# A change to a kernel

A Trainium2 kernel in Tile. Each change is traced through the code before it is run; then its result is given, and at the end why.

## The inputs

From the reference program:

~~~python
kernel_name = 'mk_conv_attn_hybrid_d2_conv_nchw128_f0d9c6'
~~~

The reference program's inputs, by name, type and shape:

~~~text
x: float32 [4, 128, 64, 64]
L0_conv_Wq: float32 [64, 128]
L0_conv_sq: float32 [64]
L0_conv_bq: float32 [64]
L0_conv_Wk: float32 [64, 128]
L0_conv_sk: float32 [64]
L0_conv_bk: float32 [64]
L0_conv_Wvg: float32 [256, 128]
L0_conv_svg: float32 [256]
L0_conv_bvg: float32 [256]
L0_conv_Wp: float32 [128, 128]
L0_conv_sp: float32 [128]
L0_conv_bp: float32 [128]
L1_attn_W: float32 [128, 128]
L1_attn_b: float32 [128]
L1_ffn_W: float32 [128, 128]
L1_ffn_V: float32 [128, 128]
L1_ffn_gamma: float32 [128]
L1_ffn_beta: float32 [128]
~~~

## The kernel

This version passes the check below. Parts that the changes do not touch are left out, as marked.

~~~python
# ... lines 1 to 5 stand in the diff
from concourse.masks import make_identity
from concourse._compat import with_exitstack
F32 = mybir.dt.float32
I32 = mybir.dt.int32
AF = mybir.ActivationFunctionType
ALU = mybir.AluOpType
AX = mybir.AxisListType
PSUM = bass.MemoryType.PSUM
DRAM = bass.MemoryType.DRAM
P = 128
B, C, N = 4, 128, 4096
DQ = 64
SCALE = DQ ** -0.5
GROUP = 4
NT = N // P
EPS_GN, EPS_LN, EPS_BN = 1e-5, 1e-5, 1e-5
QB = 512
NB = N // QB
NQ = QB // P
PAIRS = NT // 2
LAG = 2
SHIFT = 48.0
L, W = 32, 12
G = N // L
GB = QB // L
DEN_LO, DEN_HI = 2.0**-60, 2.0**100
TOL = 2.0**-18
SQ, BQ, SK, BK, SG, BG, GAMMA, BETA = range(8)
@with_exitstack
def conv_attn_hybrid_kernel(
    ctx: ExitStack,
    tc: tile.TileContext,
    x: bass.AP,
    wts: bass.AP,
    cols: bass.AP,
    rows: bass.AP,
    out: bass.AP,
):
# ... lines 44 to 49 stand in the diff
    wx_d = dram.tile([B, C, N], F32, name="wx_d")
    w = const.tile([P, 8 * P], F32, name="w")
    nc.sync.dma_start(w, wts)
    w_q, w_k, w_v, w_g, w_p, w_a, w_f, v_t = (w[:, bass.ts(i, P)] for i in range(8))
    par = const.tile([P, 8], F32, name="par")
    nc.sync.dma_start(par, cols)
    bpc = const.tile([P, 1], F32, name="bpc")
    nc.sync.dma_start(bpc, rows[3:4, :].rearrange("a p -> p a"))
    bc = const.tile([P, 4, P], F32, name="bc")
    for i in range(4):
        nc.sync.dma_start(bc[:, i, :], rows[i, :].partition_broadcast(P))
    def col(i):
        return par[:, i : i + 1]
    ident = const.tile([P, P], F32, name="ident")
    make_identity(nc, ident)
    gavg = const.tile([P, P], F32, name="gavg")
    nc.gpsimd.memset(gavg, 1.0 / GROUP)
    gview = gavg.rearrange("p (g c) -> p g c", c=GROUP)
# ... lines 68 to 71 left out
    nc.gpsimd.affine_select(
        out=gview, in_=gview, compare_op=ALU.is_ge, fill=0.0, base=GROUP - 1,
        pattern=[[GROUP, P // GROUP], [0, GROUP]], channel_multiplier=-1,
    )
    mhalf = const.tile([P, NQ], F32, name="mhalf")
    nc.gpsimd.memset(mhalf, -0.5)
    ones = const.tile([P, 1], F32, name="ones")
# ... lines 79 to 97 stand in the diff
        bad = const.tile([1, 1], I32, name="bad")
        n_ok = ps.tile([1, 1], F32, tag="f", name="n_ok")
        nc.tensor.matmul(n_ok, lhsT=par_ok[:, 0:1], rhs=ones, start=True, stop=True)
        nc.vector.tensor_scalar(bad, n_ok, P - 0.5, None, ALU.is_lt)
    again = nc.values_load(bad[0:1, 0:1], min_val=0, max_val=1, skip_runtime_bounds_check_because="a comparison gives 0 or 1")
    with tc.If(again > 0):
        general(
            tc, x, out, t2_d, wx_d,
            (w_q, w_k, w_vs, w_g, w_ps, w_a, w_f, v_t),
# ... lines 107 to 136 stand in the diff
                nonlocal o
                n, p, e, acc = fifo.popleft()
                if p == 0:
                    o = None
                o = weigh(o, n, p, e)
                if p == PAIRS - 1:
                    finish(n, o, acc)
# ... lines 144 to 158 stand in the diff
                        acc = accp.tile([P, 2, QB], F32, tag="acc", name="acc", bufs=2)
                        nc.vector.tensor_tensor(acc, first, e, ALU.add)
                    else:
                        nc.vector.tensor_tensor(acc, acc, e, ALU.add)
                    fifo.append((n, p, e, acc))
                    if len(fifo) > LAG:
# ... lines 165 to 171 stand in the diff
        def denominators(acc, at, rinv):
            nc.vector.tensor_tensor(acc[:, 0, :], acc[:, 0, :], acc[:, 1, :], ALU.add)
            m = ps_m.tile([P, NQ], F32, tag="m", name="md")
            for j in range(NQ):
                nc.tensor.matmul(
                    m[:, j : j + 1], lhsT=acc[:, 0, bass.ts(j, P)], rhs=ones,
                    start=True, stop=True,
# ... lines 179 to 182 left out
        def move(blocks, dst):
            nonlocal n_moves
            d = work.tile([P, 4, NQ, 32], F32, tag="d", name="d", bufs=2)
            nc.vector.transpose(d.rearrange("q a j i -> q j a i"), blocks)
            via = turn_d[n_moves % len(turn_d)]
# ... lines 188 to 192 left out
        def layernorm(src, dst):
            mv = stat.tile([P, NQ, 2], F32, tag="mv", name="mv")
            rstd = stat.tile([P, NQ], F32, tag="rstd", name="rstd")
            for j in range(NQ):
                s6 = stat.tile([P, 6], F32, tag="s6", name="s6")
                nc.vector.bn_stats(s6, src[j])
                nc.vector.bn_aggr(mv[:, j, :], s6)
            inv_sqrt(rstd, mv[:, :, 1], EPS_LN)
            for j in range(NQ):
                nc.vector.tensor_scalar(
                    dst[j], src[j], mv[:, j, 0:1], rstd[:, j : j + 1],
                    ALU.subtract, ALU.mult,
                )
        def tiles(t):
# ... lines 207 to 280 stand in the diff
                r = bass.ts(half, DQ)
                return k[r, bass.ts(p, P)], q[r, bass.ts(n, QB)]
            def weigh(o, n, p, e):
                if o is None:
                    o = [ps_o.tile([P, QB], F32, tag="o", name=f"o{r}") for r in range(2)]
                for h in range(2):
                    for r in range(2):
# ... lines 288 to 293 left out
            def finish(n, o, acc):
                cs, ts = bass.ts(n, QB), bass.ts(n, NQ)
                og = work.tile([P, QB], F32, tag="og", name="og")
                nc.scalar.copy(og, o[1])
                nc.vector.tensor_tensor(og, o[0], og, ALU.add)
                nc.vector.tensor_tensor(og, og, gate[:, cs], ALU.mult)
                rinv = stat.tile([P, NQ], F32, tag="rinv", name="rinv")
                xb = work.tile([P, QB], F32, tag="xb", name="xb")
                t = work.tile([P, 4, NQ, 32], F32, tag="t", name="t", bufs=2)
                yt = work.tile([P, 4, NQ, 32], F32, tag="h2", name="yt")
                ht = work.tile([P, 4, NQ, 32], F32, tag="th", name="ht")
                nc.sync.dma_start(xb, x[b, :, cs])
                nc.gpsimd.tensor_scalar(xb, xb, bpc, None, ALU.add)
                def sums():
                    denominators(acc, b * NT + n * NQ, rinv)
                    move(xb.rearrange("c (j f k) -> c j f k", j=NQ, f=4), t)
                def projection():
                    m = ps_m.tile([P, QB], F32, tag="m", name="mt")
                    nc.tensor.matmul(m, lhsT=wt["ps"], rhs=og, start=True, stop=True)
                    move(m.rearrange("c (j f k) -> c j f k", j=NQ, f=4), yt)
                def tokens():
                    for j in range(NQ):
                        nc.vector.scalar_tensor_tensor(
                            t[:, :, j, :], yt[:, :, j, :], rinv[:, j : j + 1], t[:, :, j, :],
                            ALU.mult, ALU.add,
                        )
                    nc.sync.dma_start(t_d[b, n], t)
                    layernorm(tiles(t), quarters(h[:, ts, :]))
                    move(h[:, ts, :].rearrange("q j (p i) -> q j p i", p=4), ht)
                def queries():
                    m = ps_m.tile([P, QB], F32, tag="m", name="mq")
                    nc.tensor.matmul(
# ... lines 326 to 344 stand in the diff
                    nc.tensor.matmul(
                        o, lhsT=h[:, NQ * a + 2 * i + half, :], rhs=e[:, half, :],
                        start=(a == n and i == 0 and half == 0),
# ... lines 348 to 354 stand in the diff
                for j in range(NQ):
                    nc.tensor.matmul(
                        ot, lhsT=h[:, NQ * n + j, :],
                        rhs=t[:, :, j, :, :].rearrange("q p k j -> q k p j"),
                        start=(j == 0), stop=(j == NQ - 1),
                    )
                nc.vector.tensor_reduce(
# ... lines 362 to 379 stand in the diff
                rinv = stat.tile([P, NQ], F32, tag="rinv", name="rinv")
                t = work.tile([P, 4, NQ, 32], F32, tag="t", name="t1", bufs=2)
                h2 = work.tile([P, NQ, C], F32, tag="h2", name="h2")
                th = work.tile([P, QB], F32, tag="th", name="th")
                t1 = work.tile([P, NQ, C], F32, tag="og", name="t1b")
                nc.sync.dma_start(t, t_d[b, n])
                def tokens():
                    at = (B + b) * NT + n * NQ
                    den = den_all[:, at : at + NQ]
                    nc.vector.tensor_reduce(den, slots[:, bass.ts(n, NQ), :], AX.X, ALU.add)
                    nc.vector.reciprocal(rinv, den)
                    m = ps_m.tile([P, NQ, P], F32, tag="m", name="mt")
                    for j in range(NQ):
                        nc.tensor.transpose(m[:, j, :], oacc[:, n, bass.ts(j, P)], ident)
                    for j in range(NQ):
                        nc.vector.scalar_tensor_tensor(
                            t1[:, j, :].rearrange("q (p i) -> q p i", p=4),
                            m[:, j, :].rearrange("q (p i) -> q p i", p=4), rinv[:, j : j + 1],
                            t[:, :, j, :], ALU.mult, ALU.add,
                        )
                    layernorm(quarters(t1), quarters(h2))
                def result():
                    m = ps_m.tile([P, QB], F32, tag="m", name="mr")
                    for j in range(NQ):
                        nc.tensor.transpose(m[:, bass.ts(j, P)], t1[:, j, :], ident)
                    t2 = work.tile([P, QB], F32, tag="xb", name="t2")
                    nc.scalar.copy(t2, m)
                    nc.sync.dma_start(t2_d[b, :, cs], t2)
                def turn():
                    m = ps_m.tile([P, QB], F32, tag="m", name="mh")
                    for j in range(NQ):
                        nc.tensor.transpose(m[:, bass.ts(j, P)], h2[:, j, :], ident)
                    nc.scalar.copy(th, m)
                def inputs():
# ... lines 414 to 431 stand in the diff
                        e = ep.tile([P, 2, QB], F32, tag="e", name="e")
                        for half in range(2):
                            at = NQ * a + 2 * i + half
                            nc.tensor.matmul(
                                ps[:, half, :], lhsT=qt[:, bass.ts(at, P)],
                                rhs=qt[:, bass.ts(n, QB)], start=True, stop=True,
                            )
                        for half in range(2):
                            at = NQ * a + 2 * i + half
                            nc.scalar.activation(
                                e[:, half, :], ps[:, half, :], AF.Exp, bias=shift,
                                accum_out=slots[:, at, n : n + 1],
# ... lines 444 to 449 left out
                        if o is None:
                            o = ps_o.tile([P, QB], F32, tag="o", name="o")
                        fifo.append((n, a, i, e, o))
                        clock += 1
                        if len(fifo) > LAG:
                            direct()
                            if a == n and i == 0:
# ... lines 457 to 464 stand in the diff
                                nc.sync.dma_start(
                                    t[bass.ts(f, 32), p], d[bass.ts(p, 32), f]
                                )
# ... lines 468 to 484 stand in the diff
    with ExitStack() as st:
        scan = st.enter_context(tc.tile_pool(name="scan", bufs=1))
        ps_r = st.enter_context(tc.tile_pool(name="ps_r", bufs=1, space=PSUM))
        t2 = scan.tile([P, B, N], F32, name="t2s")
        for b in range(B):
            nc.sync.dma_start(t2[:, b, :], t2_d[b])
        y = scan.tile([P, L // 2, B, G, 2], F32, name="y")
        state = scan.tile([P, B, G + 1], F32, name="state")
        nc.gpsimd.memset(state[:, :, 0:1], 0.0)
        HB = B // 2
        banks = [[ps_r.tile([P, 512], F32, tag=f"r{s}{i}", name="ps_r") for i in range(3)] for s in range(2)]
        for s in range(2):
            for i in range(3):
                nc.tensor.matmul(
                    banks[s][i][:, : HB * G], lhsT=ident, rhs=wxs[:, 0, :HB, :, 0],
                    start=True, stop=True, skip_group_check=True,
                )
        mv = scan.tile([P, 2], F32, name="bn_mv")
        nc.vector.bn_aggr(mv, bn_st.rearrange("p a b -> p (a b)"))
        gain = scan.tile([P, 1], F32, name="gain")
        inv_sqrt(gain, mv[:, 1:2], EPS_BN)
        nc.vector.tensor_mul(gain, gain, col(GAMMA))
        bias = scan.tile([P, 1], F32, name="bias")
        nc.vector.tensor_mul(bias, mv[:, 0:1], gain)
        nc.vector.tensor_sub(bias, col(BETA), bias)
        halves = [slice(s * HB, (s + 1) * HB) for s in range(2)]
        steps = list(range(L - W, L)) + list(range(L))
        def bank(k, s):
            return banks[s][k % 3][:, : HB * G].rearrange("p (b g) -> p b g", g=G)
        def at(tile_, i, bs):
            return tile_[:, i // 2, bs, :, i % 2]
        def preload(k):
            if k < len(steps):
                for s, bs in enumerate(halves):
                    nc.vector.tensor_scalar(bank(k, s), at(wxs, steps[k], bs), gain, None, ALU.mult)
        todo: deque = deque()
        preload(1)
        preload(2)
        for k, i in enumerate(steps):
            for s, bs in enumerate(halves):
                dst = state[:, bs, 1:] if k == W - 1 else at(y, i, bs)
                if k == 0:
                    nc.scalar.activation(dst, at(wxs, i, bs), AF.Sigmoid, bias=bias, scale=gain)
                    continue
                before = state[:, bs, :G] if k == W else at(y, i - 1, bs)
                nc.tensor.matmul(
                    bank(k, s), lhsT=wt["vt"], rhs=before, start=False, stop=True,
                    skip_group_check=True,
                )
                nc.scalar.activation(dst, bank(k, s), AF.Sigmoid, bias=bias)
            if k > 0:
                preload(k + 2)
            if k >= W:
                todo.extend((i - 3, b) for b in range(B) if i % 4 == 3)
                for j in range(len(todo) if i == L - 1 else min(1, len(todo))):
                    i0, b = todo.popleft()
                    to = t2[:, b, :].rearrange("p (g i s) -> p g i s", i=L // 2, s=2)
                    to = to[:, :, i0 // 2 : i0 // 2 + 2, :]
                    nc.vector.tensor_tensor(
                        to, to, y[:, i0 // 2 : i0 // 2 + 2, b, :, :].rearrange("p i g s -> p g i s"),
                        ALU.add,
                    )
                    if i0 == L - 4:
                        nc.sync.dma_start(out[b], t2[:, b, :])
        gap = scan.tile([P, B, G - 1], F32, name="gap")
        nc.vector.tensor_sub(gap, state[:, :, 1:G], at(y, L - 1, slice(0, B))[:, :, : G - 1])
        nc.vector.tensor_mul(gap, gap, gap)
        nc.vector.tensor_scalar(gap, gap, TOL * TOL, None, ALU.is_le)
        nc.vector.tensor_reduce(par_ok[:, 2:3], gap, AX.XY, ALU.min)
        nc.vector.tensor_mul(par_ok[:, 0:1], par_ok[:, 1:2], par_ok[:, 2:3])
    keep_ctx.close()
def general(tc, x, out, t2_d, wx_d, weights, col, par, bc, ident, gavg, inv_sqrt):
    nc = tc.nc
    w_q, w_k, w_vs, w_g, w_ps, w_a, w_f, v_t = weights
    QB = 256
    NQ = QB // P
    NB = N // QB
    KC = 1024
    NC = N // KC
    CS = 256
    LS = 128
    ctx = ExitStack()
    keep = ctx.enter_context(tc.tile_pool(name="gkeep", bufs=1))
    bn_st = keep.tile([P, B * NB, 6], F32, name="gbn_st")
    with ExitStack() as st:
        big = st.enter_context(tc.tile_pool(name="g_big", bufs=1))
        pp = st.enter_context(tc.tile_pool(name="g_pp", bufs=14))
        ptp = st.enter_context(tc.tile_pool(name="g_ptp", bufs=3))
        work = st.enter_context(tc.tile_pool(name="g_work", bufs=2))
        stat = st.enter_context(tc.tile_pool(name="g_stat", bufs=8))
        ps_s = st.enter_context(tc.tile_pool(name="g_ps_s", bufs=2, space=PSUM))
        ps_t = st.enter_context(tc.tile_pool(name="g_ps_t", bufs=2, space=PSUM))
        ps_o = st.enter_context(tc.tile_pool(name="g_ps_o", bufs=1, space=PSUM))
        ps_m = st.enter_context(tc.tile_pool(name="g_ps_m", bufs=1, space=PSUM))
        pending: deque = deque()
        def pop():
            if pending:
                pending.popleft()()
        def flush():
            while pending:
                pop()
        def attention(score_mm, scale, v, key_tile, finish):
            def scores(n, s):
                mx = stat.tile([P, NC], F32, tag="mx", name="mx")
                ls = stat.tile([P, NC], F32, tag="ls", name="ls")
                chunks = []
                for c in range(NC):
                    ps = ps_s.tile([P, 2, 512], F32, tag="s", name="ps")
                    for half in range(2):
                        lhsT, rhs = score_mm(n * NQ + s, c, half)
                        nc.tensor.matmul(ps[:, half, :], lhsT=lhsT, rhs=rhs, start=True, stop=True)
                    p = pp.tile([P, KC], F32, tag="p", name="p")
                    nc.vector.tensor_scalar(
                        p, ps.rearrange("p a b -> p (a b)"), scale, None, ALU.mult, ALU.max,
                        accum_out=mx[:, c : c + 1],
                    )
                    chunks.append(p)
                    pop()
                nmax = stat.tile([P, 1], F32, tag="nmax", name="nmax")
                nc.vector.tensor_reduce(nmax, mx, AX.X, ALU.max, negate=True)
                for c in range(NC):
                    nc.scalar.activation(
                        chunks[c], chunks[c], AF.Exp, bias=nmax, accum_out=ls[:, c : c + 1]
                    )
                rinv = stat.tile([P, 1], F32, tag="rinv", name="rinv")
                nc.vector.tensor_reduce(rinv, ls, AX.X, ALU.add)
                nc.vector.reciprocal(rinv, rinv)
                return chunks, rinv
            def weigh(o, probs, s, alone):
                pairs = [(c, j) for c in (2 * s, 2 * s + 1) for j in range(0, KC // P, 2)]
                ready: deque = deque()
                def products():
                    c, j, pt = ready.popleft()
# ... lines 618 to 623 left out
                for m, (c, j) in enumerate(pairs):
                    tp = ps_t.tile([P, 2, QB], F32, tag="t", name="tp")
                    for i in range(2):
                        for q in range(NQ):
                            nc.tensor.transpose(
                                tp[:, i, bass.ts(q, P)], probs[q][c][:, bass.ts(j + i, P)], ident
# ... lines 630 to 635 left out
                    ready.append((c, j, pt))
# ... lines 637 to 655 left out
        def layernorm(src, dst):
            mv = stat.tile([P, NQ, 2], F32, tag="mv", name="mv")
            rstd = stat.tile([P, NQ], F32, tag="rstd", name="rstd")
            for j in range(NQ):
                s6 = stat.tile([P, 6], F32, tag="s6", name="s6")
# ... lines 661 to 668 left out
        def group_norm(b):
            xb = big.tile([P, N], F32, tag="x", name="xb")
            for i in range(2):
                nc.sync.dma_start(xb[:, bass.ts(i, N // 2)], x[b, :, bass.ts(i, N // 2)])
            xg = big.tile([P, N], F32, tag="xg", name="xg")
            mv = stat.tile([P, 2], F32, tag="gmv", name="gmv")
            dev = stat.tile([P, 3], F32, tag="gdev", name="gdev")
            def stats():
                s6 = stat.tile([P, 8, 6], F32, tag="gs6", name="gs6", bufs=1)
                for i in range(8):
                    nc.vector.bn_stats(s6[:, i, :], xb[:, bass.ts(i, 512)])
                nc.vector.bn_aggr(mv, s6.rearrange("p a b -> p (a b)"))
            def mean():
                m = ps_m.tile([P, 1], F32, tag="m", name="gm")
                nc.tensor.matmul(m, lhsT=gavg, rhs=mv[:, 0:1], start=True, stop=True)
                nc.vector.tensor_copy(dev[:, 0:1], m)
                nc.vector.tensor_sub(dev[:, 1:2], mv[:, 0:1], dev[:, 0:1])
                nc.vector.scalar_tensor_tensor(
                    dev[:, 1:2], dev[:, 1:2], dev[:, 1:2], mv[:, 1:2], ALU.mult, ALU.add
                )
            def normalise():
                m = ps_m.tile([P, 1], F32, tag="m", name="gv")
                nc.tensor.matmul(m, lhsT=gavg, rhs=dev[:, 1:2], start=True, stop=True)
                nc.vector.tensor_copy(dev[:, 2:3], m)
                inv_sqrt(dev[:, 2:3], dev[:, 2:3], EPS_GN)
                nc.vector.tensor_scalar(
                    xg, xb, dev[:, 0:1], dev[:, 2:3], ALU.subtract, ALU.mult
                )
            return xb, xg, [stats, mean, normalise]
        def project(xg):
            q = big.tile([P, N], F32, tag="q", name="q")
            k = big.tile([P, N // 2], F32, tag="k", name="k")
            v = big.tile([P, NT, P], F32, tag="v", name="v")
            for ch in range(N // 512):
                cs = bass.ts(ch, 512)
                ps = ps_s.tile([P, 2, 512], F32, tag="s", name="pqk")
                nc.tensor.matmul(ps[:, 0, :], lhsT=w_q, rhs=xg[:, cs], start=True, stop=True)
                nc.tensor.matmul(ps[:, 1, :], lhsT=w_k, rhs=xg[:, cs], start=True, stop=True)
                nc.vector.tensor_scalar(
                    q[:, cs], ps[:, 0, :], col(SQ), col(BQ), ALU.mult, ALU.add
                )
                h = slice(0, DQ) if ch < 4 else slice(DQ, P)
                nc.vector.tensor_scalar(
                    k[h, bass.ts(ch % 4, 512)], ps[h, 1, :], par[h, SK : SK + 1],
                    par[h, BK : BK + 1], ALU.mult, ALU.add,
                )
                pv = ps_s.tile([P, 2, 512], F32, tag="s", name="pvg")
                for i in range(4):
                    nc.tensor.matmul(
                        pv[:, 0, bass.ts(i, P)], lhsT=xg[:, bass.ts(4 * ch + i, P)], rhs=w_vs,
                        start=True, stop=True,
                    )
                nc.tensor.matmul(pv[:, 1, :], lhsT=w_g, rhs=xg[:, cs], start=True, stop=True)
                vc = v[:, bass.ts(ch, 4), :]
                nc.vector.tensor_tensor(
                    vc, pv[:, 0, :].rearrange("p (i c) -> p i c", c=P),
                    bc[:, 1:2, :].to_broadcast([P, 4, P]), ALU.add,
                )
                nc.scalar.activation(vc, vc, AF.Sigmoid)
                nc.scalar.activation(
                    xg[:, cs], pv[:, 1, :], AF.Sigmoid, bias=col(BG), scale=col(SG)
                )
                pop()
            return q, k, v
        def layer0(xb, gate, q, k, v):
            t = big.tile([P, NT, C], F32, tag="t", name="t")
            h = big.tile([P, NT, C], F32, tag="h", name="h")
            qt = big.tile([P, N], F32, tag="qt", name="qt")
            def score_mm(i, c, half):
# ... lines 738 to 741 left out
            def finish(n, o, rinv):
                cs, ts = bass.ts(n, QB), bass.ts(n, NQ)
                og = work.tile([P, QB], F32, tag="og", name="og")
                nc.vector.tensor_tensor(og, o, gate[:, cs], ALU.mult)
                def tokens():
                    m = ps_m.tile([P, 2 * NQ, P], F32, tag="m", name="mt")
                    for j in range(NQ):
                        nc.tensor.transpose(m[:, j, :], xb[:, bass.ts(n * NQ + j, P)], ident)
                    for j in range(NQ):
                        nc.tensor.matmul(
                            m[:, NQ + j, :], lhsT=og[:, bass.ts(j, P)], rhs=w_ps,
                            start=True, stop=True,
                        )
                    nc.vector.tensor_tensor(
                        t[:, ts, :], m[:, :NQ, :], bc[:, 3:4, :].to_broadcast([P, NQ, P]), ALU.add
                    )
                    for j in range(NQ):
                        tj = t[:, n * NQ + j, :]
                        nc.vector.scalar_tensor_tensor(
                            tj, m[:, NQ + j, :], rinv[j], tj, ALU.mult, ALU.add
                        )
                    layernorm(t[:, ts, :], h[:, ts, :])
                ht = work.tile([P, QB], F32, tag="ht", name="ht")
                def turn():
                    m = ps_m.tile([P, QB], F32, tag="m", name="mh")
                    for j in range(NQ):
                        nc.tensor.transpose(m[:, bass.ts(j, P)], h[:, n * NQ + j, :], ident)
                    nc.scalar.copy(ht, m)
                def queries():
                    m = ps_m.tile([P, QB], F32, tag="m", name="mq")
                    nc.tensor.matmul(m, lhsT=w_a, rhs=ht, start=True, stop=True)
                    nc.vector.tensor_copy(qt[:, cs], m)
                pending.extend([tokens, turn, queries])
            attention(score_mm, SCALE, v, key_tile, finish)
            return t, h, qt
        def layer1(b, t, h, qt):
            def score_mm(i, c, half):
# ... lines 779 to 781 left out
            def finish(n, o, rinv):
                cs, ts = bass.ts(n, QB), bass.ts(n, NQ)
                og = work.tile([P, QB], F32, tag="og", name="oa")
                nc.vector.tensor_copy(og, o)
                h2 = work.tile([P, NQ, C], F32, tag="h2", name="h2")
                th = work.tile([P, 2, QB], F32, tag="th", name="th")
                def tokens():
                    m = ps_m.tile([P, NQ, P], F32, tag="m", name="mt")
                    for j in range(NQ):
                        nc.tensor.transpose(m[:, j, :], og[:, bass.ts(j, P)], ident)
                    for j in range(NQ):
                        tj = t[:, n * NQ + j, :]
                        nc.vector.scalar_tensor_tensor(
                            tj, m[:, j, :], rinv[j], tj, ALU.mult, ALU.add
                        )
                    layernorm(t[:, ts, :], h2)
                def turn():
                    m = ps_m.tile([P, 2, QB], F32, tag="m", name="mh")
                    for j in range(NQ):
                        nc.tensor.transpose(m[:, 0, bass.ts(j, P)], t[:, n * NQ + j, :], ident)
                        nc.tensor.transpose(m[:, 1, bass.ts(j, P)], h2[:, j, :], ident)
                    nc.scalar.copy(th, m)
                    nc.sync.dma_start(t2_d[b, :, cs], th[:, 0, :])
                def inputs():
                    m = ps_m.tile([P, QB], F32, tag="m", name="mw")
                    nc.tensor.matmul(m, lhsT=w_f, rhs=th[:, 1, :], start=True, stop=True)
                    wx = work.tile([P, QB], F32, tag="wx", name="wx")
                    nc.vector.tensor_copy(wx, m)
                    nc.vector.bn_stats(bn_st[:, b * NB + n, :], wx)
                    nc.sync.dma_start(wx_d[b, :, cs], wx)
                pending.extend([tokens, turn, inputs])
            attention(score_mm, 1.0, h, key_tile, finish)
        xb, xg, steps = group_norm(0)
        pending.extend(steps)
        flush()
        for b in range(B):
            q, k, v = project(xg)
            flush()
            t, h, qt = layer0(xb, xg, q, k, v)
            if b + 1 < B:
                xb, xg, steps = group_norm(b + 1)
# ... lines 823 to 825 left out
    scan = ctx.enter_context(tc.tile_pool(name="g_scan", bufs=2))
    ps_r = ctx.enter_context(tc.tile_pool(name="g_ps_r", bufs=2, space=PSUM))
    mv = keep.tile([P, 2], F32, name="gbn_mv")
# ... lines 829 to 833 left out
    for ck in range(N // CS):
        cs = bass.ts(ck, CS)
        wx = scan.tile([P, B, CS], F32, tag="wx", name="wxc")
# ... lines 837 to 845 left out
        for part in range(CS // LS):
            ps = ps_r.tile([P, LS, B], F32, tag="r", name="ps_r")
            nc.tensor.matmul(
                ps, lhsT=ident, rhs=wn[:, bass.ts(part, LS), :], start=True, stop=False,
# ... lines 850 to 862 left out
def kernel(**inputs):
# ... lines 864 to 891 left out
    for name, a in given.items():
        a = _np.ascontiguousarray(a)
        arrays[f"in_{name}_dram"] = a
        args.append(nc.dram_tensor(f"in_{name}_dram", a.shape, _mybir.dt.from_np(a.dtype), kind="ExternalInput").ap())
    args.append(nc.dram_tensor("out_0_dram", (B, C, N), F32, kind="ExternalOutput").ap())
# ... lines 897 to 900 left out
~~~

## The check

Each version is built for the chip and then run in the instruction-level simulator with its race detector on. The run must end, and the outputs must be finite and agree with the reference within bounds. A version can fail by a data race, a semaphore race, a deadlock, NaN or inf, wrong values, a read of memory that it has not written, or a refusal by the build. The simulator fills memory that was never written with NaN and refuses most reads of bytes that still belong to an earlier tile. Tile gives a tile its slot at its first write; tiles of one tag take their slots in the order in which the code first writes them, while other ready work may be reordered; a deadlock over slots is found when the kernel is built. The race detector takes semaphore waits and drains, with what follows from them, as order. Queue order serves between TensorE's matmuls and transposes, except in the row-tile case below; on another engine it does not order a compute instruction's write after an earlier compute instruction's read, whatever the distance. It also counts as data races, when nothing orders them, two engines on one PSUM bank and 32-partition quadrant, reads included; two matmuls from different row tiles of one tiling mode into one bank and quadrant; and two Pool instructions in which different Q7 cores both read or both write the same 16 partitions, the cores being counted from each operand's start partition. A wait on an engine's compute instruction covers its earlier compute instructions. Most reads of SBUF or PSUM bytes last written under another tensor's name are refused, padding included.

## Change 1, to the kernel above

~~~diff
--- before.py
+++ after.py
@@ -1,5 +1,6 @@
 from collections import deque
 from contextlib import ExitStack
+from functools import partial
 import concourse.bass as bass
 import concourse.tile as tile
 from concourse import mybir
@@ -44,6 +45,7 @@
     nc = tc.nc
     const = ctx.enter_context(tc.tile_pool(name="const", bufs=1))
     dram = ctx.enter_context(tc.tile_pool(name="dram", bufs=1, space=DRAM))
+    wxs_d = dram.tile([B, P, L // 2, G, 2], F32, name="wxs_d")
     t_d = dram.tile([B, NB, P, 4, NQ, 32], F32, name="t_d")
     turn_d = [dram.tile([P, 4, NQ, 32], F32, name=f"turn{i}_d") for i in range(8)]
     t2_d = dram.tile([B, C, N], F32, name="t2_d")
@@ -79,19 +81,20 @@
     nc.gpsimd.memset(ones, 1.0)
     shift = const.tile([P, 1], F32, name="shift")
     nc.gpsimd.memset(shift, -SHIFT)
-    w_vs = const.tile([P, P], F32, name="w_vs")
-    nc.vector.tensor_mul(w_vs, w_v, bc[:, 0, :])
-    w_ps = const.tile([P, P], F32, name="w_ps")
-    nc.vector.tensor_mul(w_ps, w_p, bc[:, 2, :])
+    nc.vector.tensor_mul(w_v, w_v, bc[:, 0, :])
+    nc.vector.tensor_mul(w_p, w_p, bc[:, 2, :])
+    w_vs, w_ps = w_v, w_p
+    par2 = const.tile([P, 2], F32, name="par2")
+    nc.vector.tensor_scalar(par2, par[:, SG : BG + 1], 0.5, None, ALU.mult)
     def inv_sqrt(dst, var, eps):
         n = dst.shape[1]
         nc.gpsimd.tensor_scalar(dst, var, eps, None, ALU.add)
         nc.gpsimd.tensor_tensor(dst, dst, mhalf[:, :n], ALU.pow)
     par_ok = const.tile([P, 4], F32, name="par_ok")
     fast(
-        tc, x, out, t_d, t2_d, turn_d,
+        tc, x, out, t_d, t2_d, wxs_d, turn_d,
         dict(qk=w[:, DQ : DQ + P], vs=w_vs, g=w_g, ps=w_ps, a=w_a, f=w_f, vt=v_t),
-        col, par, bpc, bc, ident, gavg, ones, shift, inv_sqrt, par_ok,
+        col, par, par2, bpc, bc, ident, gavg, ones, shift, inv_sqrt, par_ok,
     )
     with ExitStack() as st:
         ps = st.enter_context(tc.tile_pool(name="ps_f", bufs=1, space=PSUM))
@@ -107,30 +110,32 @@
             col, par, bc, ident, gavg, inv_sqrt,
         )
 def fast(
-    tc, x, out, t_d, t2_d, turn_d, wt, col, par, bpc, bc, ident, gavg, ones, shift, inv_sqrt, par_ok
+    tc, x, out, t_d, t2_d, wxs_d, turn_d, wt, col, par, par2, bpc, bc, ident, gavg, ones,
+    shift, inv_sqrt, par_ok,
 ):
     nc = tc.nc
     keep_ctx = ExitStack()
     keep = keep_ctx.enter_context(tc.tile_pool(name="keep", bufs=1))
-    wxs = keep.tile([P, L // 2, B, G, 2], F32, name="wxs")
     bn_st = keep.tile([P, B * NB, 6], F32, name="bn_st")
     den_all = keep.tile([P, 2 * B * NT], F32, name="den_all")
     with ExitStack() as st:
         big = st.enter_context(tc.tile_pool(name="big", bufs=1))
-        ep = st.enter_context(tc.tile_pool(name="ep", bufs=5))
+        ep = st.enter_context(tc.tile_pool(name="ep", bufs=4))
         accp = st.enter_context(tc.tile_pool(name="accp", bufs=1))
         work = st.enter_context(tc.tile_pool(name="work", bufs=1))
         stat = st.enter_context(tc.tile_pool(name="stat", bufs=4))
         ps_s = st.enter_context(tc.tile_pool(name="ps_s", bufs=2, space=PSUM))
         ps_o = st.enter_context(tc.tile_pool(name="ps_o", bufs=3, space=PSUM))
         ps_m = st.enter_context(tc.tile_pool(name="ps_m", bufs=1, space=PSUM))
+        ahead: deque = deque()
         pending: deque = deque()
         def nothing():
             pass
-        def flush():
-            while pending:
+        done = set()
+        def flush(until=None):
+            while pending and until not in done:
                 pending.popleft()()
-        def attention(score_mm, bias, scale, weigh, finish):
+        def attention(score_mm, bias, scale, weigh, finish, need):
             fifo: deque = deque()
             o = None
             def pop():
@@ -144,15 +149,13 @@
             for n in range(NB):
                 acc = first = None
                 for p in range(PAIRS):
+                    need(n, p)
                     ps = ps_s.tile([P, 2, QB], F32, tag="s", name="ps")
                     for h in range(2):
                         lhsT, rhs = score_mm(n, p, h)
                         nc.tensor.matmul(ps[:, h, :], lhsT=lhsT, rhs=rhs, start=True, stop=True)
                     e = ep.tile([P, 2, QB], F32, tag="e", name="e")
-                    if bias is None:
-                        nc.scalar.activation(e, ps, AF.Exp, scale=scale)
-                    else:
-                        nc.scalar.activation(e, ps, AF.Exp, bias=bias, scale=scale)
+                    nc.scalar.activation(e, ps, AF.Exp, scale=scale)
                     if p == 0:
                         first = e
                     elif p == 1:
@@ -165,7 +168,9 @@
                         pop()
                         if p == 0:
                             pop()
-                    if p % 2 == 0 and pending:
+                    if ahead:
+                        ahead.popleft()()
+                    elif pending and (p % 2 == 0 or len(pending) > 6):
                         pending.popleft()()
             while fifo:
                 pop()
@@ -207,74 +212,88 @@
             return [t[:, :, j, :] for j in range(NQ)]
         def quarters(t):
             return [t[:, j, :].rearrange("q (p i) -> q p i", p=4) for j in range(NQ)]
-        def group_norm(b):
-            xg = big.tile([P, N], F32, tag="xg", name="xg")
+        def prepare(b, bank):
+            nxt = keep.tile([P, 4 * N], F32, tag="next", name="nxt")
+            xg, q = nxt[:, :N], nxt[:, N : 2 * N]
+            v = nxt[:, 2 * N : 3 * N].rearrange("p (t c) -> p t c", c=P)
+            k = nxt[:, 3 * N : 3 * N + N // 2]
+            mv = stat.tile([P, 2], F32, tag="gmv", name="gmv", bufs=2)
+            dev = stat.tile([P, 3], F32, tag="gdev", name="gdev", bufs=2)
+            s6 = stat.tile([P, 8, 6], F32, tag="gs6", name="gs6", bufs=1)
             for i in range(4):
                 nc.sync.dma_start(xg[:, bass.ts(i, N // 4)], x[b, :, bass.ts(i, N // 4)])
-            mv = stat.tile([P, 2], F32, tag="gmv", name="gmv")
-            dev = stat.tile([P, 3], F32, tag="gdev", name="gdev")
-            s6 = stat.tile([P, 8, 6], F32, tag="gs6", name="gs6", bufs=1)
-            for i in range(8):
-                nc.vector.bn_stats(s6[:, i, :], xg[:, bass.ts(i, 512)])
-            nc.vector.bn_aggr(mv, s6.rearrange("p a b -> p (a b)"))
-            m = ps_m.tile([P, 1], F32, tag="m", name="gm")
-            nc.tensor.matmul(m, lhsT=gavg, rhs=mv[:, 0:1], start=True, stop=True)
-            nc.vector.tensor_copy(dev[:, 0:1], m)
-            nc.vector.tensor_sub(dev[:, 1:2], mv[:, 0:1], dev[:, 0:1])
-            nc.vector.scalar_tensor_tensor(
-                dev[:, 1:2], dev[:, 1:2], dev[:, 1:2], mv[:, 1:2], ALU.mult, ALU.add
-            )
-            m = ps_m.tile([P, 1], F32, tag="m", name="gv")
-            nc.tensor.matmul(m, lhsT=gavg, rhs=dev[:, 1:2], start=True, stop=True)
-            nc.vector.tensor_copy(dev[:, 2:3], m)
-            inv_sqrt(dev[:, 2:3], dev[:, 2:3], EPS_GN)
-            for i in range(4):
-                xs = xg[:, bass.ts(i, N // 4)]
+            def stats(i):
+                for j in range(2 * i, 2 * i + 2):
+                    nc.vector.bn_stats(s6[:, j, :], xg[:, bass.ts(j, 512)])
+            def mean():
+                nc.vector.bn_aggr(mv, s6.rearrange("p a b -> p (a b)"))
+                m = ps_m.tile([P, 1], F32, tag="m", name="gm")
+                nc.tensor.matmul(m, lhsT=gavg, rhs=mv[:, 0:1], start=True, stop=True)
+                nc.vector.tensor_copy(dev[:, 0:1], m)
+                nc.vector.tensor_sub(dev[:, 1:2], mv[:, 0:1], dev[:, 0:1])
+                nc.vector.scalar_tensor_tensor(
+                    dev[:, 1:2], dev[:, 1:2], dev[:, 1:2], mv[:, 1:2], ALU.mult, ALU.add
+                )
+            def variance():
+                m = ps_m.tile([P, 1], F32, tag="m", name="gv")
+                nc.tensor.matmul(m, lhsT=gavg, rhs=dev[:, 1:2], start=True, stop=True)
+                nc.vector.tensor_copy(dev[:, 2:3], m)
+                inv_sqrt(dev[:, 2:3], dev[:, 2:3], EPS_GN)
+            def normalise(i):
+                xs = xg[:, bass.ts(i, N // 8)]
                 nc.vector.tensor_scalar(
                     xs, xs, dev[:, 0:1], dev[:, 2:3], ALU.subtract, ALU.mult
                 )
-            return xg
-        def project(xg):
-            q = big.tile([P, N], F32, tag="q", name="q")
-            k = big.tile([P, N // 2], F32, tag="k", name="k")
-            v = big.tile([P, NT, P], F32, tag="v", name="v")
-            for ch in range(N // 512):
+            def queries_keys(ch):
                 cs = bass.ts(ch, 512)
-                ps = ps_s.tile([P, 2, 512], F32, tag="s", name="pqk")
-                nc.tensor.matmul(ps[:, 0, :], lhsT=wt["qk"], rhs=xg[:, cs], start=True, stop=True)
+                m = bank("pqk")
+                nc.tensor.matmul(m, lhsT=wt["qk"], rhs=xg[:, cs], start=True, stop=True)
                 lo, hi = slice(0, DQ), slice(DQ, P)
                 nc.vector.tensor_scalar(
-                    q[lo, cs], ps[lo, 0, :], par[lo, SQ : SQ + 1], par[lo, BQ : BQ + 1],
+                    q[lo, cs], m[lo, :], par[lo, SQ : SQ + 1], par[lo, BQ : BQ + 1],
                     ALU.mult, ALU.add,
                 )
                 nc.scalar.activation(
-                    q[hi, cs], ps[lo, 0, :], AF.Identity, bias=par[lo, BQ : BQ + 1],
+                    q[hi, cs], m[lo, :], AF.Identity, bias=par[lo, BQ : BQ + 1],
                     scale=par[lo, SQ : SQ + 1],
                 )
                 nc.vector.tensor_scalar(
-                    k[lo if ch < 4 else hi, bass.ts(ch % 4, 512)], ps[hi, 0, :],
+                    k[lo if ch < 4 else hi, bass.ts(ch % 4, 512)], m[hi, :],
                     par[hi, SK : SK + 1], par[hi, BK : BK + 1], ALU.mult, ALU.add,
                 )
-                pv = ps_s.tile([P, 2, 512], F32, tag="s", name="pvg")
+            def values(ch):
+                m = bank("pv")
                 for i in range(4):
                     nc.tensor.matmul(
-                        pv[:, 0, bass.ts(i, P)], lhsT=xg[:, bass.ts(4 * ch + i, P)], rhs=wt["vs"],
+                        m[:, bass.ts(i, P)], lhsT=xg[:, bass.ts(4 * ch + i, P)], rhs=wt["vs"],
                         start=True, stop=True,
                     )
-                nc.tensor.matmul(pv[:, 1, :], lhsT=wt["g"], rhs=xg[:, cs], start=True, stop=True)
                 vc = v[:, bass.ts(ch, 4), :]
                 nc.vector.tensor_tensor(
-                    vc, pv[:, 0, :].rearrange("p (i c) -> p i c", c=P),
+                    vc, m.rearrange("p (i c) -> p i c", c=P),
                     bc[:, 1:2, :].to_broadcast([P, 4, P]), ALU.add,
                 )
-                nc.scalar.activation(vc, vc, AF.Sigmoid)
+                nc.scalar.activation(vc, vc, AF.Tanh, scale=0.5)
+                nc.vector.tensor_scalar(vc, vc, 0.5, 0.5, ALU.mult, ALU.add)
+            def gate(ch):
+                cs = bass.ts(ch, 512)
+                m = bank("pg")
+                nc.tensor.matmul(m, lhsT=wt["g"], rhs=xg[:, cs], start=True, stop=True)
                 nc.scalar.activation(
-                    xg[:, cs], pv[:, 1, :], AF.Sigmoid, bias=col(BG), scale=col(SG)
-                )
-                if pending:
-                    pending.popleft()()
-            return q, k, v
-        def layer0(b, gate, q, k, v):
+                    xg[:, cs], m, AF.Tanh, bias=par2[:, 1:2], scale=par2[:, 0:1]
+                )
+                nc.vector.tensor_scalar(xg[:, cs], xg[:, cs], 0.5, 0.5, ALU.mult, ALU.add)
+            norm = [partial(stats, i) for i in range(4)] + [mean, variance]
+            chunks = []
+            for i in range(4):
+                pair = (i, i + 4)
+                chunks.append(
+                    [partial(normalise, c) for c in pair] + [partial(queries_keys, c) for c in pair]
+                    + [partial(values, c) for c in pair]
+                )
+            gates = [partial(gate, c) for c in range(8)]
+            return (xg, q, k, v), norm, chunks, gates
+        def layer0(b, gate, q, k, v, need):
             h = big.tile([P, NT, C], F32, tag="h", name="h")
             qt = big.tile([P, N], F32, tag="qt", name="qt")
             def score_mm(n, p, half):
@@ -326,19 +345,20 @@
                         m, lhsT=wt["a"], rhs=ht.rearrange("c f j k -> c j f k"), start=True, stop=True
                     )
                     nc.scalar.copy(qt[:, cs], m)
+                    done.add((b, n))
                 pending.extend([sums, projection, nothing, tokens, nothing, queries])
-            attention(score_mm, None, SCALE, weigh, finish)
+            attention(score_mm, None, SCALE, weigh, finish, need)
             return h, qt
         def layer1(b, h, qt):
-            oacc = big.tile([P, NB, QB], F32, tag="q", name="oacc")
-            dd = [big.tile([P, 2, NQ, NQ, NQ, 32], F32, tag="v", name="dd")]
-            tt = [big.tile([P, 2, NQ, NQ, NQ, 32], F32, tag="xg", name="tt"),
-                  big.tile([P, 1, NQ, NQ, NQ, 32], F32, tag="k", name="tt1")]
-            slots = accp.tile([P, NT, NB], F32, tag="acc", name="slots", bufs=2)
+            oacc = big.tile([P, NB, QB], F32, tag="oacc", name="oacc")
+            dd = big.tile([P, 2, NQ, NQ, NQ, 32], F32, tag="dd", name="dd")
+            tt = big.tile([P, 3, NQ, NQ, NQ, 32], F32, tag="tt", name="tt")
+            slots = accp.tile([P, NT, NB], F32, tag="slots", name="slots", bufs=2)
             fifo: deque = deque()
             turned: deque = deque()
             clock = 0
             n_turned = 0
+            parts = [0] * NB
             def direct():
                 n, a, i, e, o = fifo.popleft()
                 for half in range(2):
@@ -348,7 +368,7 @@
                         stop=(a == 0 and i == 1 and half == 1),
                     )
                 if a == 0 and i == 1:
-                    close(n, o)
+                    part(n, o)
             def reversed_products():
                 _, n, a, t = turned.popleft()
                 ot = ps_o.tile([P, QB], F32, tag="o", name="ot")
@@ -362,18 +382,14 @@
                     slots[:, bass.ts(n, NQ), a], t.rearrange("q p b k j -> q b p (k j)"),
                     AX.XY, ALU.add,
                 )
-                if n == NB - 1:
-                    nc.vector.tensor_copy(oacc[:, a, :], ot)
-                else:
-                    nc.vector.tensor_tensor(oacc[:, a, :], oacc[:, a, :], ot, ALU.add)
-                if a == 0:
-                    finish(n)
-            def close(n, o):
-                if n == NB - 1:
+                part(a, ot)
+            def part(n, o):
+                if parts[n] == 0:
                     nc.vector.tensor_copy(oacc[:, n, :], o)
                 else:
                     nc.vector.tensor_tensor(oacc[:, n, :], oacc[:, n, :], o, ALU.add)
-                if n == 0:
+                parts[n] += 1
+                if parts[n] == NB - n:
                     finish(n)
             def finish(n):
                 cs = bass.ts(n, QB)
@@ -414,18 +430,21 @@
                     m = ps_m.tile([P, QB], F32, tag="m", name="mw")
                     nc.tensor.matmul(m, lhsT=wt["f"], rhs=th, start=True, stop=True)
                     nc.vector.bn_stats(bn_st[:, b * NB + n, :], m)
-                    nc.vector.tensor_copy(
-                        wxs[:, :, b, bass.ts(n, GB), :],
-                        m.rearrange("p (g i s) -> p i g s", i=L // 2, s=2),
-                    )
+                    m = m.rearrange("p (g i s) -> p i g s", i=L // 2, s=2)
+                    if b == B - 1:
+                        nc.vector.tensor_copy(wxs[:, :, b, bass.ts(n, GB), :], m)
+                    else:
+                        wx = work.tile([P, L // 2, GB, 2], F32, tag="wx", name="wx")
+                        nc.vector.tensor_copy(wx, m)
+                        nc.sync.dma_start(wxs_d[b, :, :, bass.ts(n, GB), :], wx)
                 pending.extend([tokens, result, turn, inputs])
-            for n in range(NB - 1, -1, -1):
+            for n in [NB - 2, NB - 1] + list(range(NB - 3, -1, -1)):
                 o = None
+                flush((b, n))
                 for a in range(n, -1, -1):
                     if a < n:
-                        d = dd[0][:, n_turned % 2]
-                        k3 = n_turned % 3
-                        t = tt[0][:, k3] if k3 < 2 else tt[1][:, 0]
+                        d = dd[:, n_turned % 2]
+                        t = tt[:, n_turned % 3]
                         n_turned += 1
                     for i in range(2):
                         ps = ps_s.tile([P, 2, QB], F32, tag="s", name="ps")
@@ -457,8 +476,10 @@
                                 direct()
                         if turned and turned[0][0] <= clock:
                             reversed_products()
-                        elif pending:
+                        if pending:
                             pending.popleft()()
+                        elif ahead:
+                            ahead.popleft()()
                     if a < n:
                         for p in range(NQ):
                             for f in range(NQ):
@@ -468,17 +489,37 @@
                         turned.append((clock + 4, n, a, t))
             while fifo:
                 direct()
-            while turned:
-                reversed_products()
+            pending.extend([reversed_products] * len(turned))
+        def own_bank(name):
+            return ps_m.tile([P, 512], F32, tag="m", name=name)
+        def score_bank(name):
+            return ps_s.tile([P, 2, 512], F32, tag="s", name=name)[:, 0, :]
+        parts0, norm, chunks, gates = prepare(0, score_bank)
+        for work_ in norm + chunks[0]:
+            work_()
+        ahead.extend(sum(chunks[1:], []) + gates)
+        n_ahead = len(ahead)
+        wxs = None
+        def need(n, p):
+            if n == 0:
+                while p // 4 > 0 and n_ahead - len(ahead) < 6 * (p // 4):
+                    ahead.popleft()()
         for b in range(B):
-            xg = group_norm(b)
-            q, k, v = project(xg)
-            flush()
-            h, qt = layer0(b, xg, q, k, v)
-            flush()
+            xg, q, k, v = parts0
+            h, qt = layer0(b, xg, q, k, v, need)
+            need = lambda n, p: None
+            if b < B - 1:
+                parts0, norm, chunks, gates = prepare(b + 1, own_bank)
+                ahead.extend(norm + sum(chunks, []) + gates)
+            else:
+                wxs = keep.tile([P, L // 2, B, G, 2], F32, tag="next", name="wxs")
+                for i in range(B - 1):
+                    nc.sync.dma_start(wxs[:, :, i, :, :], wxs_d[i])
             layer1(b, h, qt)
+            while ahead:
+                ahead.popleft()()
         flush()
-        ok = big.tile([P, 2, 2 * B * NT], F32, tag="k", name="ok")
+        ok = big.tile([P, 2, 2 * B * NT], F32, tag="oacc", name="ok")
         nc.vector.tensor_scalar(ok[:, 0, :], den_all, DEN_LO, None, ALU.is_ge)
         nc.vector.tensor_scalar(ok[:, 1, :], den_all, DEN_HI, None, ALU.is_le)
         nc.vector.tensor_reduce(par_ok[:, 1:2], ok.rearrange("p a b -> p (a b)"), AX.X, ALU.min)
~~~

### Trace

1. The hunks, in order.
 - `wxs_d` is a new DRAM tile.
 - `w_v` and `w_p` are scaled in place, and `par2` is new.
 - `fast` gains arguments. `wxs` leaves its own slot, `ep` goes from 5 to 4 buffers, and `ahead` and `done` appear.
 - `flush(until)` may stop early, and `attention` calls `need(n, p)` and drains `ahead` first.
 - `group_norm` and `project` become `prepare`, on one `keep` tile of tag `next`. Sigmoid becomes Tanh plus an affine.
 - `layer0` records `done`.
 - `layer1` gets its own tags `oacc`, `dd`, `tt` and `slots`, the counter `parts`, and the block order 6, 7, 5, 4, 3, 2, 1, 0.
 - `inputs` stores through `wxs_d` for b < 3.
 - The driver loop overlaps batches and defers the last `reversed_products`.

2. Space per partition, in bytes.
 - const: 4096 + 2048 + 512 + 512 plus small tiles, about 7,424.
 - keep: 65,536 + 768 + 1,024 = 67,328.
 - big: h, qt, oacc and dd at 16,384 each, plus tt at 24,576, gives 90,112.
 - ep: 16,384. accp: 8,192 + 2,048 = 10,240.
 - work: d 4,096, t 4,096, and og, xb, h2, th, wx at 2,048 each, gives 18,432. stat: under 1 KiB.
 - The sum is about 210,800, against about 208 KiB usable on trn2 by the Trainium skill's SBUF page.
 - Against the old version: minus 1,024 (w_vs, w_ps), minus 4,096 (ep), minus 128 (gmv, gdev), plus 2,048 (slots), plus 2,048 (wx), plus 32. The total shrinks, so it fits.

3. Does `need` place chunks early enough for b = 0? `ahead` holds 18 chunk items and 8 gates. By p = 4, four are popped and `need` raises that to 6; by p = 8 it is 12, and by p = 12 it is 18. Key block p lies in chunk p // 4 and its partner in chunk p // 4 + 4, and both are in `pair = (i, i + 4)`. Steps p = 12 to 15 emit gates 0 to 3. `finish(0)` runs at n = 1, p = 0, and reads gate chunk 0. Each gate overwrites `xg[:, cs]` only after all chunks. This closes.

4. Tag `next` has one slot. `prepare(b + 1)` first writes it by the x loads, after `layer0(b)` has issued its last read of gate, q, k and v. The deferred closures `sums` to `queries` read og, xb, t and h, not the tile. `wxs` takes the slot after `layer0(3)`. This closes.

5. Is a slot cycle possible when layer 1's leftovers run inside the next layer 0? With `og` and bank `m` single-buffered, layer 1's `tokens` between layer 0's `finish` and its `projection` would be a cycle. At the end of `layer1`, `pending` holds turn(1), inputs(1) and one `reversed_products`, that of (1, 0). In `layer0(b + 1)` they pop at p = 0, 2, 4. The last calls `finish(0)`, whose four items pop at p = 6, 8, 10, 12. Layer 0's `finish(0)` comes at n = 1, so no interleaving arises. The same count puts every batch-2 `inputs` before the reads of `wxs_d`.

6. Now the counter. `parts[n] == NB - n` counts the direct product of block n and the reversed products (m, n) for m > n. That completes `oacc[:, n]`. What else does `finish(n)` need? Its `tokens` does `nc.vector.tensor_reduce(den, slots[:, bass.ts(n, NQ), :], AX.X, ALU.add)`, over all eight columns. Columns m ≥ n come from `accum_out=slots[:, at, n : n + 1]`. Columns a < n come only from `reversed_products` for (n, a), by `slots[:, bass.ts(n, NQ), a]`. The old code called `finish(n)` inside the reversed product with a == 0, after that write. The new counter of block n does not include the reversed products (n, a).

7. Run block 7, second in the order. Let E be the clock after its last score step (a = 0, i = 1). `turned.append((clock + 4, n, a, t))` gives (7, 2) due at E, (7, 1) due at E + 2 and (7, 0) due at E + 4. At E `fifo` holds (7, 0, 0) and (7, 0, 1).

8. The next step is n = 5, a = 5, i = 0, clock E + 1. Three entries exceed LAG = 2, so `direct()` takes (7, 0, 0). With `a == n and i == 0` a second `direct()` takes (7, 0, 1), which calls `part(7, o)`. `parts[7]` becomes 1 = NB - 7, so `finish(7)` extends `pending` with `tokens`. The head of `turned` is (7, 1), due at E + 2, so it does not run.

9. Is another item ahead of `tokens(7)`? `flush((b, 7))` emptied layer 0's items at the start of block 7. `finish(6)` came with the reversed product (7, 6), due 8 clocks into block 7's 16, and its four items pop by clock 12. So `pending` was empty and `if pending: pending.popleft()()` issues `tokens(7)` at E + 1. Columns 0 and 1 of `slots[:, 28:32, :]` have no earlier write. Even one step later only column 1 would be there.

10. Could Tile order it correctly? It derives dependencies from accesses in trace order, so the later reduces into `slots` become writes after this read. No printed line presets `slots`. Lines 444 to 449 are left out and sit in the score loop. The old `finish` needed no preset. For b = 0 the slot of tag `slots` is fresh, so its bytes were never written.

11. Does block 6 close? Its `finish` waits for (7, 6), 8 clocks after its own end, when (6, 0), due at 4, has run. Blocks 5 down to 1 repeat block 7's pattern: the direct product closes one clock after the block, before reversed (n, 0).

12. The rest, briefly.
 - Tanh halves with `par2` equal the sigmoid: 0.5·tanh(z/2) + 0.5.
 - `own_bank` and `score_bank` tiles are written and read within one closure.
 - `bias` is None in layer 0, so dropping that branch changes nothing.
 - PSUM stays at 4 + 3 + 1 = 8 banks.

13. Weighing: space, slot order and the DRAM staging close. The denominator read of block 7 in batch 0 is fixed by trace order on every schedule. It meets never-written SBUF, which the simulator holds as NaN. The forecast is a read of unwritten memory.

Verdict before the run: it reads memory that it has not written, or goes out of bounds (chance of passing: 4 in 100).

### Result

The version read memory that it had not written, or went out of bounds.

~~~text
RuntimeError: Attempt to read data for sbuf tensor slots_2113 (id: 279) accessed memory that's partially uninitialized
~~~

## Trying a fix

Steps 6 to 9 found this: `slots_2113` is the `slots` tile that `tokens` reduces, and "partially uninitialized" fits unwritten columns. A repair can count block n's own n reversed products besides its NB - n parts, NB events in all, while `parts` still selects copy or add.

~~~diff
--- before.py
+++ after.py
@@ -360,4 +360,5 @@
             n_turned = 0
             parts = [0] * NB
+            left = [NB] * NB
             def direct():
                 n, a, i, e, o = fifo.popleft()
@@ -384,4 +385,5 @@
                 )
                 part(a, ot)
+                settle(n)
             def part(n, o):
                 if parts[n] == 0:
@@ -390,5 +392,8 @@
                     nc.vector.tensor_tensor(oacc[:, n, :], oacc[:, n, :], o, ALU.add)
                 parts[n] += 1
-                if parts[n] == NB - n:
+                settle(n)
+            def settle(n):
+                left[n] -= 1
+                if left[n] == 0:
                     finish(n)
             def finish(n):
~~~

Every column of a block's `slots` rows now precedes `finish`. The new risk is the deferred product (1, 0), which finishes blocks 0 and 1 together: eight items, two `t` buffers. They drain in the next layer 0, with only `inputs` of block 1 left when its `finish(0)` writes `og`, so no slot cycle appears. Batch 2's stores still precede the `wxs_d` reads. No space is added. A race hidden by the first fault remains possible. Chance of passing: 80 in 100.

The patched version passed the check.

The run confirms that reads of `slots` now meet only written bytes. The patched version was not run on a chip. It cures the fault: each block's `finish` now comes after that block's last reversed product. That moves `finish` of block 7 and of blocks 5 to 1 later in the code, with the load of `t` and the items after `tokens`. "They drain in the next layer 0" holds for batches 0 to 2; batch 3 drains in the last `flush()`. Delaying the `tokens` item together with the items after it would be another place to mend.

## Why change 1 failed

The rule is the simulator's refusal of bytes never written, as the check states and the message shows. Before the change, `finish(n)` was called inside the reversed product with `a == 0`, after that block's last write into its own rows, so the position in the code protected the sum.

A chip would be harmed (not run): by the code, block 7's denominator lacks two terms and takes leftover bytes instead, since Tile orders the later writes after the read.

The trace in hindsight. The forecast was right. Steps 6 to 8 decided it, and they hold. Step 9 reaches the right end, an empty `pending`, but names the wrong cause: layer 0's last six items pop in the first six score steps of block 6, so `flush((b, 7))` finds nothing to empty. The recounts hold too: 26 items in `ahead`, three leftovers at the end of the failing version's `layer1`, 209,920 bytes before `stat` and 8 PSUM banks.

Step 10 met left-out lines in the score loop and assumed no preset of `slots` there; the message settles that doubt. It does not name the block, so block 7 stays likely.

The closings in steps 2 to 4 concern lines that the patch leaves alone, and the pass bears them out. Step 5's count does not carry over: in the patched version `layer1` leaves `inputs` of block 2 and reversed (1, 0), and that product finishes blocks 0 and 1 together. The pass therefore tests this new order, not step 5's.

To carry over. When a completion counter replaces a position test such as `a == 0` before a finishing step, list every buffer that step reads and check that each one's last writer, not only the accumulator's, comes before the count can be complete, by being counted or by its place in the code.
